# A change to a kernel

A Trainium2 kernel in raw Bass. Each change is traced through the code before it is run; then its result is given, and at the end why.

## The inputs

From the reference program:

~~~python
kernel_name = 'mk_conv_seq_d2_conv_nchw128_r2_e094ff'
~~~

The reference program's inputs, by name, type and shape:

~~~text
x: float32 [32, 64, 56, 56]
L0_conv_w1: float32 [64, 64, 3, 3]
L0_conv_gamma1: float32 [64]
L0_conv_beta1: float32 [64]
L0_conv_w2: float32 [64, 64, 3, 3]
L0_conv_gamma2: float32 [64]
L0_conv_beta2: float32 [64]
L1_conv_a: float32 [64]
L1_conv_b: float32 [64]
L1_conv_alpha_table: float32 [32, 8]
L1_conv_mix: float32 [64, 8]
L1_conv_id_gain: float32 [64]
L1_conv_bias: float32 [64]
~~~

## The kernel

This version passes the check below. Parts that the changes do not touch are left out, as marked.

~~~python
from contextlib import ExitStack
import concourse.bass as bass
from concourse import mybir
F32 = mybir.dt.float32
F16 = mybir.dt.float16
BF16 = mybir.dt.bfloat16
I32 = mybir.dt.int32
U16 = mybir.dt.uint16
ALU = mybir.AluOpType
ACT = mybir.ActivationFunctionType
AX = mybir.AxisListType
N, C, H, W = 32, 64, 56, 56
P = 2 * C
PAIRS = N // 2
PX = H * W
# ... lines 16 to 18 left out
ROWS = 7
TILE = ROWS * W
TILES = 4
# ... lines 22 to 32 left out
K = 32
R = 8
CHUNK = PX // 2
CHUNKS = 2 * PAIRS
SUB = CHUNK // 4
QUADS = 4
TABLES = 5
STEPS = 16
CENTRES = STEPS + 1
ANCHORS = CENTRES // 2 + 1
KNOTS = K + 2
T_NEAR, T_FAR, T_SQ, T_LIN, T_VAL = range(TABLES)
EDGE_QUADS = (0, 1)
MIDDLE_QUADS = (2, 3)
QUAD_ORDER = MIDDLE_QUADS + EDGE_QUADS
QUADS_OF = (QUAD_ORDER, QUAD_ORDER, EDGE_QUADS, EDGE_QUADS, EDGE_QUADS)
GROUP = 32
LIN = 6
AHEAD = 4
SHIFT = 192.0
# ... lines 53 to 57 left out
 MINUS_1, N_CST) = range(15)
BN1_S_HI, BN1_B_HI, VALUE_B = U_LO, U_HI, BN1_S
def wait_past(eng, sem, count):
    if not isinstance(count, int) or count > 0:
        eng.wait_ge(sem, count)
def in_front(eng, value):
    number = value if not hasattr(value, "offset") else value.offset * 4
# ... lines 65 to 70 stand in the diff
    with ExitStack() as ctx:
        def sb(name, shape, dt=F32):
            return ctx.enter_context(nc.sbuf_tensor(name, shape, dt))
        yout = [sb(f"yout{b}", [P, PX]) for b in range(2)]
        xin = [sb(f"xin{b}", [P, PX]) for b in range(2)]
        split = [[sb(f"split{b}{part}", [P, PX], F16) for part in range(2)] for b in range(2)]
        band_split = [[sb(f"band_split{b}{part}", [P, 2 * HB * W], F16) for part in range(2)] for b in range(2)]
# ... lines 78 to 83 left out
        rest = sb("mean_var_of_rest", [P, 2])
        apart2 = sb("between", [P, 2])
        mean2 = sb("mean2", [P, 2])
        tmp = sb("tmp", [P, 8])
        raw = [sb(f"w_raw{n}", [P, TAPS * C]) for n in range(2)]
        below = [sb(f"w_below{n}", [P, TAPS * C]) for n in range(2)]
# ... lines 90 to 98 stand in the diff
        bend = sb("bend", [P, 3, KNOTS + 1])
        coef = sb("coef", [P, 3, TABLES, CENTRES])
        step = sb("step", [P, 3, TABLES, STEPS])
        halves = sb("halves", [P, TABLES])
        dsel = sb("dsel", [P, 2, TABLES, QUADS])
        dhi16 = sb("dhi16", [P, 2, TABLES, QUADS], F16)
        dhi = sb("dhi", [P, 2, TABLES, QUADS])
        dlo = sb("dlo", [P, 2, TABLES, QUADS])
        acc = ctx.enter_context(nc.psum_tensor("acc", [P, 2 * TILES, BANK], F32))
        ps_mean = acc[:, 0, TILE:TILE + 2]
        ps_small = acc[:, 2 * TILES - 1, TILE:BANK]
        par, cst, thr = keep["par"], keep["cst"], keep["thr"]
# ... lines 111 to 113 left out
        small_loaded = sem("small_loaded")
        loaded = [sem(f"x_loaded{b}") for b in range(2)]
        stored = keep["y_stored"]
        early_loaded = sem("early_x_loaded")
        late_loaded = sem("late_x_loaded")
        early_hi = sem("early_hi_done")
        early_lo = sem("early_lo_done")
        halo_hi = sem("halo_hi_done")
        halo_lo = sem("halo_lo_done")
        w_chain = sem("w_chain")
        w_ready = sem("first_weights_ready")
# ... lines 125 to 130 stand in the diff
        steps_ready = sem("steps_ready")
        chain = sem("table_chain")
        normed = sem("normed")
        band_hi = sem("first_band_hi_done")
        band_lo = sem("first_band_lo_done")
        halo_chain = sem("halo_chain")
# ... lines 137 to 148 left out
        block = keep["block"]
# ... lines 150 to 168 left out
        def halo_row(t, band):
            own = slice(band * C, (band + 1) * C)
            row = HB - 1 if band == 0 else 0
            return bands(t)[own, :, row, :]
# ... lines 173 to 183 left out
        def _(sp):
            for first, end in EARLY_ROWS:
                sp.dma_start(xin[0][:, first * W:end * W], x[0][:, first * W:end * W]).then_inc(early_loaded, 16)
            for first, end in LATE_ROWS:
                sp.dma_start(xin[0][:, first * W:end * W], x[0][:, first * W:end * W]).then_inc(late_loaded, 16)
            sp.dma_start(xin[1][:, :], x[1]).then_inc(loaded[1], 16)
            for half in range(2):
# ... lines 191 to 199 stand in the diff
                return images[1][:, :, 0:W], images[0][:, :, CHUNK - W:CHUNK]
            def load(g, b, conv):
                if conv == 0:
                    parts = [(xin[b][:, :], x[g])]
                else:
                    below, above = halo_rows(y1[g - PAIRS])
                    parts = [(xin[b][:, :], y1[g - PAIRS]), (halo_of(halo[b], 0), below), (halo_of(halo[b], 1), above)]
                return [(to, in_front(sp, frm)) for to, frm in parts]
            def body(i, n, dst, conv):
                base = conv * PAIRS
                if n == 2 * half_rounds - 1:
                    for c in range(AHEAD):
                        px = slice(c % 2 * CHUNK, (c % 2 + 1) * CHUNK)
                        sp.wait_ge(stored[c // 2], 16 * (half_rounds + 1))
                        y_to, x_to = keep["opening"](c)
                        sp.dma_start(y_to[:, :], y2[c // 2][:, px]).then_inc(keep["y_loaded"][c], 16)
                        sp.dma_start(x_to[:, :], x[c // 2][:, px]).then_inc(keep["x_loaded"][c], 16)
                def load_after(g, b):
                    following = load(g + 2, b, conv)
                    used = in_front(sp, lo_late(g, conv))
                    sp.wait_ge(lo_done, used)
                    for to, frm in following:
                        sp.dma_start(to, frm).then_inc(loaded[b], 16)
                def store(g, b):
                    place = in_front(sp, dst[g - base])
                    done = in_front(sp, 2 * g + 2)
                    sp.wait_ge(evacuated, done)
                    sp.dma_start(place, yout[b][:, :]).then_inc(stored[b], 16)
# ... lines 228 to 234 left out
                for b in range(2):
                    if n == half_rounds - 1:
                        sp.wait_ge(lo_done, lo_late(2 * i + b, 0))
                        sp.wait_ge(stored[b], 16)
                        for to, frm in load(PAIRS + b, b, 1):
                            sp.dma_start(to, frm).then_inc(loaded[b], 16)
                    if b == 0 and is_last(n):
                        store(2 * i + 1, 1)
            rounds(sp, 0, lambda i, n: body(i, n, y1, 0))
            for b in range(2):
                sp.wait_ge(stored[b], 16 * half_rounds)
            rounds(sp, 1, lambda i, n: body(i, n, y2, 1))
        @block.gpsimd
        def _(pool):
            done = [0]
            def link(ins):
                done[0] += 1
                ins.then_inc(pool_chain, 1)
                pool.wait_ge(pool_chain, done[0])
            link(pool.memset(avg[:, :], 0.0))
            for base in (0, -C, C):
                link(pool.affine_select(out=avg[:, :], in_=avg[:, :], compare_op=ALU.not_equal, fill=0.5,
                                        base=base, pattern=[[-1, P]], channel_multiplier=1))
            pool.memset(tmp[:, 7:8], 0.0).then_inc(averaging_ready, 1)
            link(pool.memset(keep["ident"][:, :], 0.0))
            link(pool.affine_select(out=keep["ident"][:, :], in_=keep["ident"][:, :], compare_op=ALU.not_equal, fill=1.0,
                                    base=0, pattern=[[-1, P]], channel_multiplier=1))
# ... lines 262 to 276 stand in the diff
            link(pool.tensor_tensor(signs[1][:, :], signs[1][:, :], below[1][:, :], ALU.subtract))
            pool.wait_ge(w_chain, 2)
            for part in range(2):
                pool.tensor_scalar(w[1][part][:, :], signs[1][:, :], row_scale[:, part:part + 1],
                                   None, ALU.mult).then_inc(second_weights_ready, 1)
            pool.wait_ge(steps_ready, 1)
            for t in range(TABLES):
                for half in range(2):
                    for q in range(QUADS):
                        for part, d in enumerate((dhi, dlo)):
                            link(pool.tensor_scalar(keep["diag"][part][:, half, t, q, :], ident4[:, :],
                                                    d[:, half, t, q:q + 1], None, ALU.mult))
            keep["diag_ready"] = (pool_chain, done[0])
# ... lines 290 to 294 left out
        def _(act):
            def first_bands(b):
                act.wait_ge(bn_ready, 1)
                for n, (first, end) in enumerate(BAND_PIECES):
# ... lines 299 to 351 left out
            def convolve(conv):
# ... lines 353 to 362 left out
                act.activation(tmp[:, 2:3], tmp[:, 1:2], ACT.Sqrt).then_inc(root_ready, 1)
                act.wait_ge(bn_ready, conv + 1)
            for half in range(2):
                act.dma_start(raw[0][half * C:(half + 1) * C, :], wts[0]).then_inc(w_loaded[0], 16)
            act.wait_ge(w_chain, 1)
            act.activation(tmp[:, 5:6], row_scale[:, 0:1], ACT.Sqrt)
# ... lines 369 to 371 left out
        def _(dve):
            count = {w_chain: 0, chain: 0, tail: 0}
            def link(ins, of):
                count[of] += 1
                ins.then_inc(of, 1)
                dve.wait_ge(of, count[of])
            for part, scale in enumerate((SPLIT, 1.0)):
# ... lines 379 to 386 left out
            def lo_parts(g, b, conv):
                if conv == 1:
# ... lines 389 to 395 left out
                    dve.tensor_scalar(halo[b][:, :], halo[b][:, :], cst[:, BN1_S:BN1_S + 1], cst[:, BN1_B:BN1_B + 1],
                                      ALU.mult, ALU.add).then_inc(halo_chain, 1)
# ... lines 398 to 405 left out
                    for band in range(BANDS):
                        dve.wait_ge(halo_hi, 2 * so_far + band + 1)
                        dve.scalar_tensor_tensor(out=halo_row(band_split[b][1], band),
                                                 in0=halo_row(band_split[b][0], band), scalar=-SPLIT,
                                                 in1=halo_of(halo[b], band), op0=ALU.mult,
                                                 op1=ALU.add).then_inc(halo_lo, 1)
                    if split_up(g, conv):
                        for n, (first, end) in enumerate(BAND_PIECES):
                            dve.wait_ge(band_hi, n + 1)
                            dve.wait_ge(normed, n + 1)
                            for r in range(2):
                                dve.scalar_tensor_tensor(out=split_bands(b, 1, first, end)[:, r],
                                                         in0=split_bands(b, 0, first, end)[:, r], scalar=-SPLIT,
                                                         in1=x_bands(b, first, end)[:, r], op0=ALU.mult,
                                                         op1=ALU.add).then_inc(band_lo if n < 2 else lo_done, 1)
                        return
                    dve.wait_ge(hi_done, late(g) - 1)
                    for r in range(2):
                        image = xin[b][:, r * CHUNK:(r + 1) * CHUNK].rearrange("p (h w) -> p h w", h=BAND)
                        dve.scalar_tensor_tensor(out=band_inner(band_split[b][1])[:, r],
                                                 in0=band_inner(band_split[b][0])[:, r], scalar=-SPLIT, in1=image,
                                                 op0=ALU.mult, op1=ALU.add).then_inc(lo_done, 1)
                    return
                for early, first, end in pieces(g, conv):
# ... lines 430 to 435 left out
                    dve.scalar_tensor_tensor(out=inner(split[b][1], first, end), in0=inner(split[b][0], first, end),
                                             scalar=-SPLIT, in1=rows(xin[b], first, end), op0=ALU.mult,
                                             op1=ALU.add).then_inc(early_lo if early else lo_done, 1)
            def take_last_stats(g, base):
                for t in range(COUNTS):
                    k, r = divmod(t, 2)
                    dve.wait_ge(tile_done, TILES * g + k + 1)
                    dve.bn_stats(stats[:, COUNTS * (g - base) + t, :], acc[:, 2 * k + r, 0:TILE]).then_inc(counted, 1)
            def scaled_parameters():
                link(dve.tensor_scalar(par_hi[:, :], par[:, GAMMA1:BETA1 + 1], 1.0 / SPLIT, None, ALU.mult), chain)
            def most_of_stats(conv):
# ... lines 447 to 449 left out
                link(dve.tensor_scalar(most_scaled[:, 1:2], most_scaled[:, 1:2], EPS, None, ALU.add), tail)
            def take_stats(g, b, base):
                for t in range(COUNTS):
                    part, r, k = t // 4, t // 2 % 2, t // 4 * 2 + t % 2
                    dve.wait_ge(evacuated, 2 * g + 1 + part)
                    own = slice((r * TILES + k) * TILE, (r * TILES + k + 1) * TILE)
                    dve.bn_stats(stats[:, bass.ds(COUNTS * (g - base) + t, 1), :], yout[b][:, own]).then_inc(counted, 1)
# ... lines 457 to 460 left out
            def normalised_tables():
# ... lines 462 to 464 left out
                for to, at in ((0, 2), (1, 2), (K + 2, K + 1), (K + 3, K + 1)):
                    link(dve.tensor_copy(ctl[:, :, to:to + 1], ctl[:, :, at:at + 1]), chain)
                link(dve.tensor_reduce(amax[:, :], ctl[:, :, :], AX.X, ALU.max, apply_absolute_value=True), chain)
                link(dve.tensor_scalar(amax[:, :], amax[:, :], 1e-20, None, ALU.max), chain)
                link(dve.reciprocal(inv[:, :], amax[:, :]), chain)
                link(dve.tensor_scalar(inv[:, :], inv[:, :], WIDEN, None, ALU.mult), chain)
                link(dve.tensor_copy(col(INV_AMP), inv[:, 0:1]), chain)
                link(dve.tensor_scalar(col(AMP), amax[:, 0:1], 1 / WIDEN, None, ALU.mult), chain)
                for l in range(3):
                    link(dve.tensor_scalar(ctl[:, l, :], ctl[:, l, :], inv[:, l:l + 1], None, ALU.mult), chain)
            def coefficients():
                def knots(t, first, count, by):
                    return t[:, :, first:first + by * (count - 1) + 1:by]
                link(dve.memset(bend[:, :, :], 0.0), chain)
                link(dve.tensor_tensor(bend[:, :, 0:KNOTS], ctl[:, :, 0:KNOTS], ctl[:, :, 2:KNOTS + 2], ALU.add), chain)
                link(dve.scalar_tensor_tensor(out=bend[:, :, 0:KNOTS], in0=ctl[:, :, 1:KNOTS + 1], scalar=-2.0,
                                              in1=bend[:, :, 0:KNOTS], op0=ALU.mult, op1=ALU.add), chain)
                for start, first, count in ((0, 0, ANCHORS), (1, 4, ANCHORS - 1)):
                    at = slice(start, CENTRES, 2)
                    before, here, after = (knots(ctl, first + n, count, 4) for n in range(3))
                    value, slope, square = (coef[:, :, t, at] for t in (T_VAL, T_LIN, T_SQ))
                    link(dve.tensor_tensor(value, before, after, ALU.add), chain)
                    link(dve.scalar_tensor_tensor(out=value, in0=here, scalar=4.0, in1=value, op0=ALU.mult,
                                                  op1=ALU.add), chain)
                    link(dve.tensor_tensor(slope, after, before, ALU.subtract), chain)
                    link(dve.tensor_copy(square, knots(bend, first, count, 4)), chain)
                    link(dve.tensor_tensor(coef[:, :, T_NEAR, at], knots(bend, 1 + 2 * start, count, 4),
                                           square, ALU.subtract), chain)
                link(dve.tensor_tensor(coef[:, :, T_FAR, :], knots(bend, 0, CENTRES, 2), knots(bend, 2, CENTRES, 2),
                                       ALU.add), chain)
                link(dve.scalar_tensor_tensor(out=coef[:, :, T_FAR, :], in0=knots(bend, 1, CENTRES, 2), scalar=-2.0,
                                              in1=coef[:, :, T_FAR, :], op0=ALU.mult, op1=ALU.add), chain)
                for t, f in ((T_VAL, 1 / 6), (T_SQ, 1 / 2), (T_LIN, 1 / 2), (T_NEAR, 1 / 6), (T_FAR, 1 / 6)):
                    link(dve.tensor_scalar(coef[:, :, t, :], coef[:, :, t, :], f, None, ALU.mult), chain)
            def steps():
                for l in range(3):
                    link(dve.tensor_tensor(step[:, l, :, :], coef[:, l, :, 1:CENTRES], coef[:, l, :, 0:STEPS],
                                           ALU.subtract), chain)
                    signed = step[:, l, :, 0:STEPS:2]
                    link(dve.tensor_scalar(signed, signed, 0.5, None, ALU.mult), chain)
                signed = step[:, 0, :, 0:STEPS:2]
# ... lines 506 to 517 stand in the diff
                                  ALU.subtract).then_inc(steps_ready, 1)
            def position_constants():
                def col(c):
                    return cst[:, c:c + 1]
                half_k = (K - 1) / 2
                link(dve.tensor_scalar(col(U_S), par[:, SP_A:SP_A + 1], half_k * POINT, None, ALU.mult), chain)
                link(dve.tensor_scalar(col(U_FLOOR), par[:, SP_B:SP_B + 1], 1.0, half_k, ALU.add, ALU.mult), chain)
                link(dve.tensor_scalar(col(U_FLOOR), col(U_FLOOR), 1.0, POINT, ALU.add, ALU.mult), chain)
                link(dve.tensor_scalar(col(U_LO), col(U_FLOOR), 0.0, TOP, ALU.max, ALU.min), chain)
                rising = col(U_HI)
                link(dve.tensor_scalar(rising, col(U_S), 0.0, None, ALU.is_ge), chain)
                link(dve.tensor_scalar(tmp[:, 6:7], rising, TOP, None, ALU.mult), chain)
                link(dve.tensor_tensor(col(NEG_B2), col(U_LO), rising, ALU.mult), chain)
                link(dve.tensor_tensor(col(U_HI), tmp[:, 6:7], col(U_LO), ALU.max), chain)
                link(dve.tensor_copy(col(U_LO), col(NEG_B2)), chain)
            def position_bias():
# ... lines 534 to 536 left out
                link(dve.scalar_tensor_tensor(out=col(U_B), in0=col(U_S), scalar=col(BN2_B), in1=col(U_FLOOR),
                                              op0=ALU.mult, op1=ALU.add), tail)
            def norm(conv, s, gamma):
# ... lines 540 to 543 left out
                link(dve.scalar_tensor_tensor(out=mv[:, :], in0=rest[:, :], scalar=1 / PAIRS, in1=most_scaled[:, :],
                                              op0=ALU.mult, op1=ALU.add), tail)
                link(dve.scalar_tensor_tensor(out=square, in0=gap, scalar=(PAIRS - 1) / PAIRS ** 2, in1=gap,
                                              op0=ALU.mult, op1=ALU.mult), tail)
                dve.tensor_tensor(mv[:, 1:2], mv[:, 1:2], square, ALU.add).then_inc(stats_ready, 1)
                dve.wait_ge(mean_ready, conv + 1)
                dve.wait_ge(stats_ready, conv + 1)
                var, minus_mean = tmp[:, 1:2], mean2[:, 0:1]
                link(dve.tensor_tensor(tmp[:, 0:1], mv[:, 0:1], ps_mean[:, 0:1], ALU.subtract), tail)
                dve.scalar_tensor_tensor(out=var, in0=tmp[:, 0:1], scalar=tmp[:, 0:1], in1=ps_mean[:, 1:2],
                                         op0=ALU.mult, op1=ALU.add).then_inc(var_ready, 1)
# ... lines 555 to 557 left out
                root, r, t = tmp[:, 2:3], tmp[:, 3:4], tmp[:, 4:5]
                link(dve.reciprocal(r, root), tail)
                link(dve.scalar_tensor_tensor(out=t, in0=r, scalar=var, in1=r, op0=ALU.mult, op1=ALU.mult), tail)
                link(dve.tensor_scalar(t, t, -0.5, 1.5, ALU.mult, ALU.add), tail)
                scale, bias = cst[:, s:s + 1], cst[:, s + 1:s + 2]
                if conv == 0:
# ... lines 564 to 566 left out
                    dve.scalar_tensor_tensor(out=bias_hi, in0=minus_mean, scalar=scale_hi, in1=par_hi[:, 1:2],
                                             op0=ALU.mult, op1=ALU.add).then_inc(bn_ready, 1)
                link(dve.scalar_tensor_tensor(out=scale, in0=r, scalar=t, in1=par[:, gamma:gamma + 1],
                                              op0=ALU.mult, op1=ALU.mult), tail)
                dve.scalar_tensor_tensor(out=bias, in0=minus_mean, scalar=scale, in1=par[:, gamma + 1:gamma + 2],
                                         op0=ALU.mult,
                                         op1=ALU.add).then_inc(bn_plain_ready if conv == 0 else bn_ready, 1)
            for conv, (s, gamma) in enumerate(((BN1_S, GAMMA1), (BN2_S, GAMMA2))):
                base = conv * PAIRS
                lo_parts(base, 0, conv)
                def body(i, n):
                    lo_parts(2 * i + 1, 1, conv)
                    take_stats(2 * i, 0, base)
# ... lines 580 to 586 left out
                    if is_last(n):
                        most_of_stats(conv)
                        take_last_stats(2 * i + 1, base)
                    else:
                        take_stats(2 * i + 1, 1, base)
                    if n == 0:
                        scaled_parameters()
                        coefficients()
                    if n == half_rounds:
                        position_constants()
                rounds(dve, conv, body)
                norm(conv, s, gamma)
            position_bias()
# ... lines 600 to 608 stand in the diff
                for tap, part in TAP_PARTS:
                    if part not in parts:
                        continue
                    dy, dx = tap // 3 - 1, tap % 3 - 1
                    cols = slice(max(0, -dx), W - max(0, dx))
                    from_cols = slice(max(0, dx), W - max(0, -dx))
                    for r in range(2):
                        own = slice(r * C, (r + 1) * C)
                        for h in range(2):
# ... lines 618 to 623 left out
                            to = acc[h * C:(h + 1) * C, 2 * k + r, 0:TILE].rearrange("p (y x) -> p y x", y=ROWS)
                            mm = pe.matmul(to[:, top:end, cols], weights[part][own, tap * C:(tap + 1) * C],
                                           image[own, first + dy + top:first + dy + end, from_cols],
                                           start=(tap, part) == TAP_PARTS[0], stop=(tap, part) == TAP_PARTS[-1])
                return mm
# ... lines 629 to 691 left out
def spline(nc, sem, keep, y2, x, out):
    with ExitStack() as ctx:
        def sb(name, shape, dt=F32):
            return ctx.enter_context(nc.sbuf_tensor(name, shape, dt))
        place, lin = keep["zbuf"], keep["lin"]
        edge_mask = [[], []]
        for s in (1, 0):
            edge_mask[s] = [sb(f"edge_mask{s}{q}", [P, 4, CHUNK], BF16) for q in range(len(EDGE_QUADS))]
            if s == 1:
                cell = [sb(f"cell{b}", [P, CHUNK], BF16) for b in range(2)]
        cell4 = [sb(f"cell4{b}", [P, 4, CHUNK], BF16) for b in range(2)]
        middle_mask = [sb(f"middle_mask{q}", [P, 4, CHUNK], BF16) for q in range(len(MIDDLE_QUADS))]
        offset = [sb(f"offset{b}", [P, CHUNK], I32) for b in range(2)]
        poly = [sb(f"poly{b}", [P, CHUNK]) for b in range(2)]
        far = [sb(f"far{b}", [P, CHUNK]) for b in range(2)]
        far_sq = sb("far_sq", [P, CHUNK])
        dist_sq = sb("dist_sq", [P, CHUNK])
        tab = [ctx.enter_context(nc.psum_tensor(f"tab{s}", [P, 4, BANK], F32)) for s in range(2)]
        cst, par, thr, first = keep["cst"], keep["par"], keep["thr"], keep["first"]
        y_loaded, x_loaded = keep["y_loaded"], keep["x_loaded"]
        copied = [sem(f"cell_copied{b}") for b in range(2)]
        stored = [sem(f"out_stored{b}") for b in range(LIN)]
        x_added = sem("x_added")
        far_added = sem("far_part_added")
        scaled = sem("scaled")
        sum_ready = sem("sum_ready")
# ... lines 718 to 743 left out
        block = keep["block"]
# ... lines 745 to 748 left out
        def summed(c, t):
            return tab[(c + t) % 2][:, :, 0:SUB]
        def mask_of(c, q):
            return edge_mask[c % 2][EDGE_QUADS.index(q)] if q in EDGE_QUADS else middle_mask[MIDDLE_QUADS.index(q)]
        def dve_masks(c):
            return len(QUAD_ORDER) + c * len(MIDDLE_QUADS) if c >= 0 else 0
        def edge_masks(c):
            return max(c, 0) * len(EDGE_QUADS)
        def used(c, t):
            return TABLES * c + t + 1
        def image_half(t, c):
            return t[c // 2][:, (c % 2) * CHUNK:(c % 2 + 1) * CHUNK]
# ... lines 761 to 764 left out
        def half(t, h):
            return t[:, h * 2 * SUB:(h + 1) * 2 * SUB]
        def spread_half(h, s):
            return (cell4[0][:, 2 * s:2 * s + 2, h * 2 * SUB:(h + 1) * 2 * SUB].rearrange("p j (u x) -> p j u x", u=2),
                    tab[s][:, :, 0:SUB].rearrange("p (j u) x -> p j u x", u=2))
        def conv_buffers_free(eng):
            for b in range(2):
                eng.wait_ge(keep["y_stored"][b], 16 * PAIRS)
        @block.sync
        def _(sp):
            def load(c):
                if c < LIN:
                    sp.wait_ge(sum_ready, AHEAD)
                wait_past(sp, stored[c % LIN], 16 * (c // LIN))
                sp.dma_start(lin_of(c)[:, :], image_half(y2, c)).then_inc(y_loaded[c % LIN], 16)
            def spread(c):
# ... lines 781 to 789 stand in the diff
                sp.dma_start(image_half(out, c), lin_of(c)[:, :]).then_inc(stored[c % LIN], 16)
            conv_buffers_free(sp)
            spread(1)
            for c in range(CHUNKS):
                if c + 4 < CHUNKS:
                    load(c + 4)
                if c + 2 < CHUNKS:
                    spread(c + 2)
# ... lines 798 to 800 left out
            for half in range(2):
                own = slice(half * 2 * SUB, (half + 1) * 2 * SUB)
                sp.wait_ge(whole, CHUNKS + 2 * half + 1)
                sp.dma_start(dst[:, own], lin_of(c)[:, own]).then_inc(stored[c % LIN], 16)
            for b in range(LIN):
                sp.wait_ge(stored[b], 16 * (len(range(b, CHUNKS, LIN)) + (b == c % LIN)))
        @block.gpsimd
        def _(pool):
            def add_x(c):
                pool.wait_ge(scaled, c - AHEAD + 1)
                pool.dma_start(lin_of(c)[:, :], image_half(x, c), accum_op=ALU.add).then_inc(x_added, 16)
            def add_far(c):
                pool.wait_ge(far_part_ready, c + 1)
                pool.dma_start(lin_of(c)[:, :], far[c % 2][:, :], accum_op=ALU.add).then_inc(far_added, 16)
# ... lines 815 to 819 left out
        def _(act):
# ... lines 821 to 833 left out
            def cells(c):
# ... lines 835 to 839 left out
                upper = place[c % 2][:, :].bitcast(U16)[:, 1:2 * CHUNK:2]
                act.activation(cell[c % 2][:, :], upper, ACT.Identity, bias=cc(CELL_B),
                               scale=2.0 ** -9).then_inc(cell_ready, 1)
            def position_half(h):
                act.wait_ge(sum_ready if h else sum_half, 1)
                act.activation(half(place[0], h), half(lin_of(0), h), ACT.Identity, bias=cc(U_B),
                               scale=cc(U_S)).then_inc(place_ready if h else place_half, 1)
            def cells_half(h):
                act.wait_ge(fixed_ready if h else fixed_half, 1)
                upper = place[0][:, :].bitcast(U16)[:, h * 4 * SUB + 1:(h + 1) * 4 * SUB:2]
                act.activation(half(cell[0], h), upper, ACT.Identity, bias=cc(CELL_B),
                               scale=2.0 ** -9).then_inc(cell_ready if h else cell_half, 1)
            def take_spread(h, s):
                act.wait_ge(spread_ready, 2 * h + s + 1)
                to, frm = spread_half(h, s)
                act.activation(to, frm, ACT.Copy).then_inc(taken_by_act, 1)
            def distance(c):
                act.wait_ge(offset_ready, c + 1)
                wait_past(act, whole, c - 1)
                act.activation(poly[c % 2][:, :], offset[c % 2][:, :], ACT.Abs, scale=1 / POINT).then_inc(dist_ready, 1)
# ... lines 860 to 867 left out
            def distance_square(c):
# ... lines 869 to 871 left out
                act.activation(dist_sq[:, :], offset[c % 2][:, :], ACT.Square, scale=1 / POINT).then_inc(dist_sq_ready, 1)
            def edge(c, q):
                act.wait_ge(copied[c % 2], copies(c))
                wait_past(act, table_ready, TABLES * (c - 1))
                act.activation(mask_of(c, q)[:, :, :], cell4[c % 2][:, :, :], ACT.Sign,
                               bias=thr[:, q:q + 1]).then_inc(sign_mask_ready, 1)
# ... lines 878 to 893 left out
            for q in EDGE_QUADS:
                edge(1, q)
            distance(1)
            for c in range(1, CHUNKS):
# ... lines 898 to 906 left out
                if c + 1 < CHUNKS:
                    for q in EDGE_QUADS:
# ... lines 909 to 911 left out
        def _(dve):
            def total(c):
                dve.wait_ge(y_loaded[c], 16)
                dve.wait_ge(x_loaded[c], 16)
                y_in, x_in = keep["opening"](c)
                dve.scalar_tensor_tensor(out=lin[c][:, :], in0=y_in[:, :], scalar=cc(BN2_S), in1=x_in[:, :],
                                         op0=ALU.mult, op1=ALU.add).then_inc(sum_ready, 1)
            def total_half(h):
                dve.wait_ge(y_loaded[0], 16)
                dve.wait_ge(x_loaded[0], 16)
                y_in, x_in = keep["opening"](0)
                dve.scalar_tensor_tensor(out=half(lin[0], h), in0=half(y_in, h), scalar=cc(BN2_S), in1=half(x_in, h),
                                         op0=ALU.mult, op1=ALU.add).then_inc(sum_ready if h else sum_half, 1)
            def fixed_half_chunk(h):
                dve.wait_ge(place_ready if h else place_half, 1)
                dve.tensor_scalar(half(place[0], h).bitcast(I32), half(place[0], h), cc(U_LO), cc(U_HI), ALU.max,
                                  ALU.min).then_inc(fixed_ready if h else fixed_half, 1)
            def take_spread(h, s):
                dve.wait_ge(spread_ready, 2 * h + s + 1)
                to, frm = spread_half(h, s)
                dve.tensor_copy(to, frm).then_inc(taken_by_dve, 1)
            def value_constants():
                dve.tensor_scalar(cc(NEG_B2), cc(BN2_B), -1.0, None, ALU.mult).then_inc(constants, 1)
                dve.scalar_tensor_tensor(out=cc(VALUE_B), in0=par[:, ID_GAIN:ID_GAIN + 1], scalar=cc(BN2_B),
                                         in1=par[:, BIAS:BIAS + 1], op0=ALU.mult, op1=ALU.add).then_inc(constants, 1)
                dve.wait_ge(constants, 2)
                for name in ("first", "plain"):
                    base = keep[name][:, T_VAL:T_VAL + 1]
                    dve.scalar_tensor_tensor(out=base, in0=cc(VALUE_B), scalar=cc(INV_AMP), in1=base, op0=ALU.mult,
                                             op1=ALU.add).then_inc(constants, 1)
# ... lines 942 to 950 left out
            def offsets(c):
# ... lines 952 to 954 left out
                dve.tensor_scalar(offset[c % 2][:, :], place[c % 2][:, :].bitcast(I32), 5, 5,
                                  ALU.logical_shift_left, ALU.arith_shift_right).then_inc(offset_ready, 1)
            def middle(c, q):
                dve.wait_ge(copied[c % 2], copies(c))
                dve.wait_ge(middle_used, c)
                dve.tensor_scalar(mask_of(c, q)[:, :, :], cell4[c % 2][:, :, :], thr[:, q:q + 1], None,
                                  ALU.is_ge).then_inc(mask_ready, 1)
            def first_masks(h, quads):
                dve.wait_ge(taken_by_act, 2 * h + 1)
                dve.wait_ge(taken_by_dve, 1)
                own = slice(h * 2 * SUB, (h + 1) * 2 * SUB)
                for q in quads:
                    dve.tensor_scalar(mask_of(0, q)[:, :, own], cell4[0][:, :, own], keep["above"][:, q:q + 1],
                                      2.0 if q in EDGE_QUADS else 1.0, ALU.is_ge,
                                      ALU.mult).then_inc(mask_ready if h else mask_half, 1)
            def base(c, t):
                return (keep["plain"] if c == 0 else first)[:, t:t + 1]
            def near_cube(c):
                dve.wait_ge(far_ready, c + 1)
                dve.wait_ge(table_ready, used(c, T_NEAR))
                dve.scalar_tensor_tensor(out=quarters(poly[c % 2]), in0=summed(c, T_NEAR), scalar=base(c, T_NEAR),
                                         in1=quarters(poly[c % 2]), op0=ALU.add, op1=ALU.mult).then_inc(table_used, 1)
            def far_cube(c):
                dve.wait_ge(far_sq_ready, c + 1)
                dve.wait_ge(table_ready, used(c, T_FAR))
                dve.scalar_tensor_tensor(out=quarters(far[c % 2]), in0=summed(c, T_FAR), scalar=base(c, T_FAR),
                                         in1=quarters(far[c % 2]), op0=ALU.add, op1=ALU.mult).then_inc(table_used, 1)
# ... lines 982 to 986 left out
            def square(c):
                dve.wait_ge(dist_sq_ready, c + 1)
                dve.wait_ge(table_ready, used(c, T_SQ))
                dve.scalar_tensor_tensor(out=quarters(poly[c % 2]), in0=summed(c, T_SQ), scalar=base(c, T_SQ),
                                         in1=quarters(dist_sq), op0=ALU.add,
                                         op1=ALU.mult).then_inc(table_used, 1)
            def slope(c):
                dve.wait_ge(far_part_ready, c + 1)
                dve.wait_ge(table_ready, used(c, T_LIN))
                dve.scalar_tensor_tensor(out=quarters(far_sq), in0=summed(c, T_LIN), scalar=base(c, T_LIN),
                                         in1=quarters(offset[c % 2]), op0=ALU.add, op1=ALU.mult).then_inc(table_used, 1)
            def add_slope(c):
                dve.wait_ge(table_used, used(c, T_LIN))
                dve.scalar_tensor_tensor(out=poly[c % 2][:, :], in0=far_sq[:, :], scalar=1 / POINT,
                                         in1=poly[c % 2][:, :], op0=ALU.mult, op1=ALU.add).then_inc(slope_ready, 1)
            def value(c):
                dve.wait_ge(slope_ready, c + 1)
                dve.wait_ge(table_ready, used(c, T_VAL))
                dve.scalar_tensor_tensor(out=quarters(poly[c % 2]), in0=summed(c, T_VAL), scalar=base(c, T_VAL),
                                         in1=quarters(poly[c % 2]), op0=ALU.add, op1=ALU.add).then_inc(table_used, 1)
            def finish(c):
                dve.wait_ge(table_used, used(c, T_VAL))
                dve.wait_ge(far_added, 16 * (c + 1))
                dve.scalar_tensor_tensor(out=lin_of(c)[:, :], in0=poly[c % 2][:, :], scalar=cc(AMP),
                                         in1=lin_of(c)[:, :], op0=ALU.mult, op1=ALU.add).then_inc(whole, 1)
            def closing_quarters():
# ... lines 1013 to 1015 left out
                for sub in range(4):
                    own = slice(sub * SUB, (sub + 1) * SUB)
                    dve.wait_ge(table_ready, used(c, T_VAL) + sub)
                    dve.scalar_tensor_tensor(out=poly[c % 2][:, own], in0=summed(c, T_VAL)[:, sub, :],
                                             scalar=base(c, T_VAL), in1=poly[c % 2][:, own], op0=ALU.add,
                                             op1=ALU.add).then_inc(table_used, 1)
                    dve.wait_ge(table_used, used(c, T_VAL) + sub)
                    dve.scalar_tensor_tensor(out=lin_of(c)[:, own], in0=poly[c % 2][:, own], scalar=cc(AMP),
                                             in1=lin_of(c)[:, own], op0=ALU.mult, op1=ALU.add).then_inc(whole, 1)
# ... lines 1025 to 1030 left out
            first_masks(0, MIDDLE_QUADS)
            fixed(1)
            first_masks(0, EDGE_QUADS)
# ... lines 1034 to 1043 left out
            middle(1, MIDDLE_QUADS[0])
# ... lines 1045 to 1047 left out
            middle(1, MIDDLE_QUADS[1])
# ... lines 1049 to 1052 left out
            for c in range(1, CHUNKS):
# ... lines 1054 to 1060 left out
                if c + 1 < CHUNKS:
                    middle(c + 1, MIDDLE_QUADS[0])
                far_cube(c)
                far_part(c)
                if c + 1 < CHUNKS:
                    middle(c + 1, MIDDLE_QUADS[1])
# ... lines 1067 to 1073 left out
        def _(pe):
            def product(c, t, q, sub):
                for part in range(2):
                    for j in range(4):
                        mm = pe.matmul(tab[(c + t) % 2][j * GROUP:(j + 1) * GROUP, sub, 0:SUB],
                                       keep["diag"][part][:, j % 2, t, q, :],
                                       mask_of(c, q)[:, j, sub * SUB:(sub + 1) * SUB],
                                       start=(q == QUADS_OF[t][0] and part == 0),
                                       stop=(t != T_SQ and q == QUADS_OF[t][-1] and part == 1))
                return mm
            def add_near_part(c, sub):
                for j in range(4):
                    mm = pe.matmul(tab[(c + T_SQ) % 2][j * GROUP:(j + 1) * GROUP, sub, 0:SUB],
                                   keep["ident"][:, j * GROUP:(j + 1) * GROUP],
                                   poly[c % 2][:, sub * SUB:(sub + 1) * SUB], start=False, stop=True)
                return mm
            def spread_cells(h, s):
# ... lines 1091 to 1103 stand in the diff
                    for q in QUAD_ORDER:
                        pe.wait_ge(taken_by_act, 2)
                        pe.wait_ge(mask_ready if h else mask_half, QUAD_ORDER.index(q) + 1)
                        for sub in (2 * h, 2 * h + 1):
                            mm = product(0, T_NEAR, q, sub)
                mm.then_inc(table_ready, 1)
            def wait_for_mask(c, q):
                if q in EDGE_QUADS:
                    pe.wait_ge(sign_mask_ready, edge_masks(c - 1) + EDGE_QUADS.index(q) + 1)
                else:
                    pe.wait_ge(mask_ready, dve_masks(c - 1) + MIDDLE_QUADS.index(q) + 1)
            def table(c, t):
                wait_past(pe, table_used, used(c, t) - 2)
                if c == CHUNKS - 1 and t == T_VAL:
                    for sub in range(4):
                        for q in QUADS_OF[t]:
                            mm = product(c, t, q, sub)
                        mm.then_inc(table_ready, 1)
                    return
                for q in QUADS_OF[t]:
                    if t == 0:
                        wait_for_mask(c, q)
                    for sub in range(4):
                        mm = product(c, t, q, sub)
                    if t == T_FAR and q == MIDDLE_QUADS[-1]:
                        mm.then_inc(middle_used, 1)
                if t == T_SQ:
                    pe.wait_ge(table_used, used(c, T_NEAR))
                    for sub in range(4):
                        mm = add_near_part(c, sub)
                mm.then_inc(table_ready, 1)
            pe.wait_ge(*keep["diag_ready"])
# ... lines 1136 to 1144 left out
def build(nc, x, w1, w2, par_dram, mix_t, alpha_t, out):
    y1 = nc.dram_tensor("y1_scratch", (PAIRS, P, PX), F32).ap()
# ... lines 1147 to 1149 left out
    with ExitStack() as ctx:
        def sb(name, shape, dt=F32):
            return ctx.enter_context(nc.sbuf_tensor(name, shape, dt))
        def sem(name):
            return ctx.enter_context(nc.semaphore(name))
        keep = {
            "par": sb("par_sb", [P, N_PAR]),
            "cst": sb("cst", [P, N_CST]),
            "thr": sb("thr", [P, QUADS]),
            "ident": sb("ident", [P, P]),
            "first": sb("first", [P, TABLES]),
            "plain": sb("plain", [P, TABLES]),
            "above": sb("above", [P, QUADS]),
            "zbuf": [sb(f"zbuf{b}", [P, CHUNK]) for b in range(2)],
            "lin": [sb(f"lin{b}", [P, CHUNK]) for b in range(LIN)],
            "y_stored": [sem(f"y_stored{b}") for b in range(2)],
            "y_loaded": [sem(f"y_loaded{b}") for b in range(LIN)],
            "x_loaded": [sem(f"x_loaded_for_sum{b}") for b in range(AHEAD)],
            "diag": [sb(f"diag{i}", [P, 2, TABLES, QUADS, GROUP], F16) for i in range(2)],
        }
        keep["block"] = ctx.enter_context(nc.Block())
        keep["opening"] = lambda c: (keep["zbuf"][c], keep["lin"][c]) if c < 2 else (keep["lin"][c], keep["lin"][LIN + 1 - c])
        convolutions(nc, sem, keep, (w1, w2), par_dram, mix_t, alpha_t, x_pairs, y1, y2)
        spline(nc, sem, keep, y2, x_pairs, out_pairs)
def kernel(x, L0_conv_w1, L0_conv_gamma1, L0_conv_beta1, L0_conv_w2, L0_conv_gamma2, L0_conv_beta2,
           L1_conv_a, L1_conv_b, L1_conv_alpha_table, L1_conv_mix, L1_conv_id_gain, L1_conv_bias):
    import numpy as np
    import concourse.bacc as bacc
    from concourse.bass_utils import run_bass_kernel_spmd
    arrays = {
# ... lines 1180 to 1184 left out
        "mix_t": np.ascontiguousarray(np.asarray(L1_conv_mix).T),
# ... lines 1186 to 1193 left out
~~~

## The check

Each version is built for the chip and then run in the instruction-level simulator with its race detector on. The run must end, and the outputs must be finite and agree with the reference within bounds. A version can fail by a data race, a semaphore race, a deadlock, NaN or inf, wrong values, a read of memory that it has not written, or a refusal by the build. The simulator fills memory that was never written with NaN and refuses most reads of bytes that still belong to an earlier tile. The race detector takes semaphore waits and drains, with what follows from them, as order. Queue order serves between TensorE's matmuls and transposes, except in the row-tile case below; on another engine it does not order a compute instruction's write after an earlier compute instruction's read, whatever the distance. It also counts as data races, when nothing orders them, two engines on one PSUM bank and 32-partition quadrant, reads included; two matmuls from different row tiles of one tiling mode into one bank and quadrant; and two Pool instructions in which different Q7 cores both read or both write the same 16 partitions, the cores being counted from each operand's start partition. A wait on an engine's compute instruction covers its earlier compute instructions. Most reads of SBUF or PSUM bytes last written under another tensor's name are refused, padding included.

## Change 1, to the kernel above

~~~diff
--- before.py
+++ after.py
@@ -65,6 +65,8 @@
     if not isinstance(number, int):
         eng.to_reg(number)
     return value
+def by_group(t, step, first):
+    return bass.AP(t[:, :].tensor, t[:, first:first + 1].offset, [list(t[:, :].ap[0]), [step, GROUP], [0, 4]])
 def step_at(q, g):
     return 2 * (4 * (q % 2) + g) + (q in MIDDLE_QUADS)
 def convolutions(nc, sem, keep, wts, par_dram, mix_t, alpha_t, x, y1, y2):
@@ -90,9 +92,11 @@
         signs = [sb(f"w_signs{n}", [P, TAPS * C]) for n in range(2)]
         row_scale = sb("row_scale", [P, 2])
         mix_sb = sb("mix_sb", [R, P])
-        mix_by_group = sb("mix_by_group", [R, 2, P])
         alpha_sb = sb("alpha_sb", [R, K])
         ident4 = sb("ident4", [P, GROUP])
+        turn4 = sb("turn4", [P, GROUP])
+        turn = sb("turn", [P, 1])
+        of_group = sb("of_group", [P, 4])
         ctl = sb("ctl", [P, 3, K + 4])
         amax = sb("amax", [P, 3])
         inv = sb("inv", [P, 3])
@@ -125,6 +129,7 @@
         second_weights_ready = sem("second_weights_ready")
         pool_chain = sem("pool_chain")
         averaging_ready = sem("averaging_ready")
+        groups_ready = sem("groups_ready")
         table_ready = sem("table_ready")
         table_copied = sem("table_copied")
         tile_begun = sem("tile_begun")
@@ -191,9 +196,6 @@
                 sp.dma_start(raw[1][half * C:(half + 1) * C, :], wts[1]).then_inc(w_loaded[1], 16)
                 sp.dma_start(par[half * C:(half + 1) * C, :], par_dram).then_inc(small_loaded, 16)
                 sp.dma_start(mix_sb[:, half * C:(half + 1) * C], mix_t).then_inc(small_loaded, 16)
-                for g in range(4):
-                    sp.dma_start(mix_by_group[:, half, g * GROUP:(g + 1) * GROUP],
-                                 mix_t[:, half * GROUP:(half + 1) * GROUP]).then_inc(small_loaded, 16)
             sp.dma_start(alpha_sb[:, :], alpha_t).then_inc(small_loaded, 16)
             def halo_rows(t):
                 images = t.rearrange("(h c) (r x) -> h c r x", h=BANDS, r=2)
@@ -262,15 +264,14 @@
             link(pool.memset(ident4[:, :], 0.0))
             for g in range(4):
                 link(pool.affine_select(out=ident4[:, :], in_=ident4[:, :], compare_op=ALU.not_equal, fill=1.0,
-                                        base=-g * GROUP, pattern=[[-1, GROUP]], channel_multiplier=1))
+                                        base=-g, pattern=[[-4, GROUP]], channel_multiplier=1))
+            link(pool.memset(turn4[:, :], 0.0))
+            for g in range(1, 4):
+                link(pool.affine_select(out=turn4[:, :], in_=turn4[:, :], compare_op=ALU.not_equal, fill=4.0 * g,
+                                        base=-g, pattern=[[-4, GROUP]], channel_multiplier=1))
+            pool.memset(tmp[:, 6:7], 0.0).then_inc(groups_ready, 1)
             link(pool.memset(cst[:, CELL_B:CELL_B + 1], SHIFT - 0.5 + 2.0 ** -10))
             link(pool.memset(cst[:, MINUS_1:MINUS_1 + 1], -1.0))
-            for q in range(QUADS):
-                for g in range(4):
-                    above = SHIFT + 2 * (step_at(q, g) + 1)
-                    link(pool.memset(thr[g * GROUP:(g + 1) * GROUP, q:q + 1],
-                                     0.5 - above if q in EDGE_QUADS else above))
-                    link(pool.memset(keep["above"][g * GROUP:(g + 1) * GROUP, q:q + 1], above))
             pool.wait_ge(w_loaded[1], 32)
             link(pool.tensor_scalar(below[1][:, :], raw[1][:, :], 0.0, None, ALU.is_lt))
             link(pool.tensor_scalar(signs[1][:, :], raw[1][:, :], 0.0, None, ALU.is_gt))
@@ -506,12 +507,27 @@
                 link(dve.tensor_reduce(halves[:, :], signed, AX.X, ALU.add), chain)
                 link(dve.tensor_copy(keep["plain"][:, :], coef[:, 0, :, 0]), chain)
                 link(dve.tensor_tensor(keep["first"][:, :], keep["plain"][:, :], halves[:, :], ALU.add), chain)
+                dve.wait_ge(groups_ready, 1)
+                link(dve.tensor_reduce(turn[:, :], turn4[:, :], AX.X, ALU.add), chain)
+                for q in range(QUADS):
+                    lowest = SHIFT + 2 * (step_at(q, 0) + 1)
+                    link(dve.tensor_scalar(keep["above"][:, q:q + 1], turn[:, :], lowest, None, ALU.add), chain)
+                    if q in EDGE_QUADS:
+                        link(dve.tensor_scalar(thr[:, q:q + 1], turn[:, :], -1.0, 0.5 - lowest, ALU.mult, ALU.add), chain)
+                    else:
+                        link(dve.tensor_scalar(thr[:, q:q + 1], turn[:, :], lowest, None, ALU.add), chain)
+                for g in range(4):
+                    link(dve.tensor_scalar(of_group[:, g:g + 1], turn[:, :], 4.0 * g, None, ALU.is_equal), chain)
                 for half in range(2):
-                    for g in range(4):
-                        own = slice(g * GROUP, (g + 1) * GROUP)
-                        for odd, quads in enumerate((EDGE_QUADS, MIDDLE_QUADS)):
-                            link(dve.tensor_copy(dsel[own, half, :, quads[0]:quads[1] + 1],
-                                                 step[own, 1 + half, :, 2 * g + odd:STEPS:8]), chain)
+                    for odd, quads in enumerate((EDGE_QUADS, MIDDLE_QUADS)):
+                        to = dsel[:, half, :, quads[0]:quads[1] + 1]
+                        for g in range(4):
+                            frm = step[:, 1 + half, :, 2 * g + odd:STEPS:8]
+                            if g == 0:
+                                link(dve.tensor_scalar(to, frm, of_group[:, g:g + 1], None, ALU.mult), chain)
+                            else:
+                                link(dve.scalar_tensor_tensor(out=to, in0=frm, scalar=of_group[:, g:g + 1], in1=to,
+                                                              op0=ALU.mult, op1=ALU.add), chain)
                 link(dve.tensor_copy(dhi16[:, :, :, :], dsel[:, :, :, :]), chain)
                 link(dve.tensor_copy(dhi[:, :, :, :], dhi16[:, :, :, :]), chain)
                 dve.tensor_tensor(dlo[:, :, :, :], dsel[:, :, :, :], dhi[:, :, :, :],
@@ -600,9 +616,9 @@
         @block.tensor
         def _(pe):
             def spline_tables():
-                pe.wait_ge(small_loaded, 13 * 16)
+                pe.wait_ge(small_loaded, 5 * 16)
                 pe.wait_ge(evacuated, 2)
-                for l, mix in enumerate((mix_sb[:, :], mix_by_group[:, 0, :], mix_by_group[:, 1, :])):
+                for l, mix in enumerate((mix_sb[:, :], by_group(mix_sb, 1, 0), by_group(mix_sb, 1, GROUP))):
                     mm = pe.matmul(ps_small[:, l * K:(l + 1) * K], mix, alpha_sb[:, :], start=True, stop=True)
                 mm.then_inc(table_ready, 1)
             def taps(b, weights, conv, k, parts):
@@ -781,9 +797,10 @@
                 sp.wait_ge(cell_ready, c + 1)
                 wait_past(sp, mask_ready, dve_masks(c - 2))
                 wait_past(sp, sign_mask_ready, edge_masks(c - 2))
-                for g in range(4):
-                    for j in range(4):
-                        sp.dma_start(cell4[c % 2][g * GROUP:(g + 1) * GROUP, j, :],
+                for turn in range(4):
+                    for g in range(4):
+                        j = (g + turn) % 4
+                        sp.dma_start(cell4[c % 2][g:P:4, j, :],
                                      cell[c % 2][j * GROUP:(j + 1) * GROUP, :]).then_inc(copied[c % 2], 16)
             def store(c):
                 sp.wait_ge(whole, c + 1)
@@ -1091,13 +1108,11 @@
                 pe.wait_ge(cell_ready if h else cell_half, 1)
                 if h:
                     pe.wait_ge(taken_by_dve if s else taken_by_act, 1)
-                ones = keep["ident"][:, :].bitcast(BF16)
                 for j in (2 * s, 2 * s + 1):
                     for u in range(2):
-                        for g in range(4):
-                            mm = pe.matmul(tab[s][g * GROUP:(g + 1) * GROUP, 2 * (j % 2) + u, 0:SUB],
-                                           ones[:, 2 * GROUP * j + 1:2 * GROUP * (j + 1):2],
-                                           cell[0][:, (2 * h + u) * SUB:(2 * h + u + 1) * SUB], start=True, stop=True)
+                        mm = pe.matmul(tab[s][:, 2 * (j % 2) + u, 0:SUB],
+                                       by_group(keep["ident"][:, :].bitcast(BF16), 2, 2 * GROUP * j + 1),
+                                       cell[0][:, (2 * h + u) * SUB:(2 * h + u + 1) * SUB], start=True, stop=True)
                 mm.then_inc(spread_ready, 1)
             def first_table():
                 for h in range(2):
~~~

### Trace

**Step 1. The hunks in order.**
- A new helper `by_group(t, step, first)` builds an access pattern: dim 0 of `t`, then `[step, 32]`, then `[0, 4]`.
- SBUF: `mix_by_group` goes; `turn4`, `turn` and `of_group` come in.
- A new semaphore `groups_ready`.
- SP: eight loads on `small_loaded` go.
- Pool: `ident4` is interleaved, `turn4` is built, `tmp[:, 6:7]` is set with an increment of `groups_ready`, and the memsets of `thr` and `above` go.
- DVE `steps()`: makes `turn`, `above`, `thr`, `of_group`, and `dsel` by masked sums.
- PE `spline_tables`: the wait falls to 5 * 16, with new stationary operands.
- SP `spread`: destination `cell4[c % 2][g:P:4, j, :]`, reordered.
- PE `spread_cells`: one 128-column matmul in place of four 32-column ones.

**Step 2. `by_group` indices.** Free position 4m+g reads element `first + step*m`. For `mix_sb`, first 0: output partition 4m+g gets mix column m; with first 32, column 32+m. The old layout gave partition 32g+m the same columns. `mix_sb` is [8, 128], filled by two loads of 64 columns, so columns 0..63 are written. For the bitcast identity, first = 64j+1 and step 2: the last index at j=3 is 193+62 = 255, inside 256. An odd 16-bit index is the upper half of an fp32, which is 1.0 in bf16 where the identity is 1. Output partition 4m+g therefore receives `cell[0]` row 32j+m.

**Step 3. Is the operand legal?** Dim 0 is copied from the tensor, so it steps exactly one row, as the Trainium skill's SBUF page demands of compute engines. Later dims step inside the row: 32 by 4 = 128 columns, the full stationary width. A repeat of 0 is on a read. The odd bf16 start is 2-byte aligned, which that page allows. The bf16 load now has 128 weights and may take fast weight load; the TensorE page gives a column-step range of -1,023 to 1,024, and steps 2 and 0 lie inside. It does not say how chunks are cut from a two-level pattern. The chunks of 32 positions each cover eight whole m values, so nothing found contradicts the operand. The helper takes tensor and offset from the same view `t`, bitcast included; that the view carries its dtype in `.tensor` is not shown and stays a small risk.

**Step 4. `small_loaded`.** Old count: two halves of (1 par + 1 mix + 4 groups) = 12, plus alpha = 13. New: 2 * 2 + 1 = 5, total 80. `pe.wait_ge(small_loaded, 5 * 16)` needs every load, so no partial count can satisfy it. Any other wait on this semaphore would be in lines left out; none printed remains.

**Step 5. Pool.** `ident4`: `base=-g, pattern=[[-4, GROUP]]` gives p - g - 4m, zero at p = 4m+g, filled with 1.0. Four passes mark every partition once. `turn4`: zeroed, then g = 1..3 fill 4g at the same spots; each row's sum is 4*(p mod 4): p=0 gives 0, p=70 gives 8, p=127 gives 12. Each is linked with a wait on `pool_chain`, so no Pool instruction overtakes across cores. The following `pool.memset(tmp[:, 6:7], 0.0)` issues after those waits and alone increments `groups_ready`, so value 1 implies that `turn4` is complete. Its neighbour, the memset of `cst`, touches other bytes on the same partition split. `keep["diag_ready"]` takes `done[0]`, which recounts itself.

**Step 6. Can `tmp[:, 6:7]` race?** DVE writes it in `position_constants` at `n == half_rounds`. DVE waits for `groups_ready` in `steps()`. The call to `steps()` is in left-out lines. `coefficients()` at n == 0 makes its input, and a gap at lines 580 to 586 precedes the `position_constants` call in the body. Were the call later than `position_constants`, two writes would be unordered except through other waits. Pool also increments `second_weights_ready` after the memset; conv 1 consumes the second weights, and DVE at `n == half_rounds` already takes statistics of conv 1 through `evacuated`. The wait by PE on `second_weights_ready` is not printed, but those weights are Pool's product and must be awaited there. The chain Pool, PE, evacuation, DVE orders the memset before the write. Other columns of `tmp` are different bytes. No race follows.

**Step 7. Does the new DVE wait deadlock?** Before the `groups_ready` increment, Pool's printed waits are only on its own `pool_chain`; the wait on `w_loaded[1]` and the one on `steps_ready` come later. No cycle forms.

**Step 8. Thresholds.** `step_at(q, g)` = `step_at(q, 0)` + 2g, so above = 192 + 2*(step_at(q,0)+1) + 4g, equal to `lowest + turn`. For q=3, g=3: step 15, above 224; lowest is 192+2*10 = 212, plus 12 = 224. Edge `thr` = -turn + 0.5 - lowest = 0.5 - above. For q=0, g=2: step 4, above 202; 194 + 8 = 202, so -201.5 in both forms. All are exact in fp32. The fp32 immediates match the VectorE pages.

**Step 9. Who orders `thr` and `above` for readers?** Both are now written by DVE with chain waits, before `steps_ready`. Pool waits on `steps_ready` and then builds `diag`. ACT's `edge` waits for `copied`, whose DMA waits for `cell_ready`, which rests on DVE's `fixed` and `sum_ready`, later on the DVE queue. A wait on an engine's compute instruction covers its earlier compute instructions. DVE's own reads in `first_masks` and `middle` follow the chain waits. Closed.

**Step 10. `dsel`.** `of_group[:, g]` is 1.0 where turn == 4g, else 0. For odd=0, g=3: source indices 6 and 14, equal to `step_at(0,3)` and `step_at(1,3)`. For odd=1, g=0: 1 and 9, equal to `step_at(2,0)` and `step_at(3,0)`. Shapes are [P, 5, 2] on both sides. At g == 0 `tensor_scalar` writes without reading `to`, so no unwritten bytes enter; the later passes add in place with identical patterns. The `step` rows of all partitions are written, so the zero products are finite. Products by 1 and sums with 0 keep the values. Each is linked, so the next read has its semaphore, which the DRAIN warning requires. All inputs start at partition 0, avoiding the different-quadrant hang.

**Step 11. `diag` and products.** `diag[p, ..., m]` = d[p] at p = 4m+g. The product for group j sums the four partitions 4m..4m+3, each holding channel 32j+m's cell against its own threshold. Layer 1 + j%2 holds mix column 32*(j%2)+m, matching the channel within its image. The output goes to partition 32j+m, as before.

**Step 12. `spread` DMAs.** `g:P:4` gives 32 partitions, g, g+4 ... 124+g. Row 4m+g gets `cell` row 32j+m, the same as step 2. Turn 0 has j=g; turn 3, g=3 has j=2; sixteen pairs (g, j) occur once each, so 16 * 16 = 256 increments remain and `copies(c)` is unaffected. The partition stepping is in dim 0, where the DMA page says the DGE takes it. Destinations are disjoint rows or columns, so unordered DMAs do not overlap in bytes. The previous use of `cell4` is protected by the unchanged mask waits.

**Step 13. `spread_cells` PSUM.** Banks are 2*(j%2)+u: s=0 uses j 0,1 and banks 0..3 of `tab[0]`; s=1 likewise in `tab[1]`. Each bank has one matmul with `start=True` over all four quadrants and 392 columns, inside 512. The removed four wrote the same bytes. `taken_by_act` and `taken_by_dve` still guard h=1. K is 128 throughout, so there are no distinct row tiles. `spread_ready` counts one per call, as before.

**Step 14. Weighing.** Space shrinks by 1024 bytes against small additions. Layout, thresholds, tables and both spreading paths agree on partition 4m+g. The riskiest new access is the bf16 repeated-column stationary read through `by_group(keep["ident"][:, :].bitcast(BF16), 2, 2 * GROUP * j + 1)`; the line `[list(t[:, :].ap[0]), [step, GROUP], [0, 4]]` keeps it to one row step and in bounds. The residual doubt is how the builder accepts that operand. The forecast is that the version passes.

Verdict before the run: it passes the check (chance of passing: 83 in 100).

### Result

The version was refused by the build.

~~~text
AssertionError: matmul: the stationary operand (lhsT) lowers to [[128, 8], [1, 32], [0, 4]], which must be a [K, M] pattern with exactly one free dimension (got 3 dims including the partition dim); slice or rearrange lhsT so its free dims merge (the compiler back end: "RHS AP can only have one free dimension")
  line 182, in rounds: body(first, first)
  line 700, in body: conv_pair(2 * i + b, b, w[conv], conv)
  line 691, in conv_pair: spline_tables()
  line 622, in spline_tables: mm = pe.matmul(ps_small[:, l * K:(l + 1) * K], mix, alpha_sb[:, :], start=True, stop=True)
~~~

## Trying a fix

The message refuses the stationary operand [[128, 8], [1, 32], [0, 4]]. The 8 rows are R, and [1, 32], [0, 4] come from `[step, GROUP], [0, 4]` in `by_group`, which the change introduced. They cannot merge, because the column advances only after four repeats, while lhsT takes one free dimension. Step 3 called this legal. `spread_cells` has the same slip with [2, 32], [0, 4]. A repair can store the repeated columns contiguously. Pool can copy the mix before it increments `groups_ready`. The spreading matrix needs 512 BF16 columns, 1024 bytes, and the spline's printed tensors and `keep` already take about 212,800 bytes of the about 208 KiB usable. It therefore borrows `edge_mask[1][1]`, unused until `edge(1, 1)`, which must wait for all four `spread_ready` increments.

~~~diff
--- before.py
+++ after.py
@@ -66,6 +66,6 @@
         eng.to_reg(number)
     return value
-def by_group(t, step, first):
-    return bass.AP(t[:, :].tensor, t[:, first:first + 1].offset, [list(t[:, :].ap[0]), [step, GROUP], [0, 4]])
+def by_group(t, count):
+    return bass.AP(t[:, :].tensor, t[:, 0:1].offset, [list(t[:, :].ap[0]), [1, count], [0, 4]])
 def step_at(q, g):
     return 2 * (4 * (q % 2) + g) + (q in MIDDLE_QUADS)
@@ -93,4 +93,5 @@
         row_scale = sb("row_scale", [P, 2])
         mix_sb = sb("mix_sb", [R, P])
+        mix_by_group = sb("mix_by_group", [R, 2 * P])
         alpha_sb = sb("alpha_sb", [R, K])
         ident4 = sb("ident4", [P, GROUP])
@@ -270,4 +271,6 @@
                 link(pool.affine_select(out=turn4[:, :], in_=turn4[:, :], compare_op=ALU.not_equal, fill=4.0 * g,
                                         base=-g, pattern=[[-4, GROUP]], channel_multiplier=1))
+            pool.wait_ge(small_loaded, 5 * 16)
+            link(pool.tensor_copy(mix_by_group[:, :].rearrange("r (x g) -> r x g", g=4), by_group(mix_sb, 2 * GROUP)))
             pool.memset(tmp[:, 6:7], 0.0).then_inc(groups_ready, 1)
             link(pool.memset(cst[:, CELL_B:CELL_B + 1], SHIFT - 0.5 + 2.0 ** -10))
@@ -618,6 +621,7 @@
             def spline_tables():
                 pe.wait_ge(small_loaded, 5 * 16)
+                pe.wait_ge(groups_ready, 1)
                 pe.wait_ge(evacuated, 2)
-                for l, mix in enumerate((mix_sb[:, :], by_group(mix_sb, 1, 0), by_group(mix_sb, 1, GROUP))):
+                for l, mix in enumerate((mix_sb[:, :], mix_by_group[:, 0:P], mix_by_group[:, P:2 * P])):
                     mm = pe.matmul(ps_small[:, l * K:(l + 1) * K], mix, alpha_sb[:, :], start=True, stop=True)
                 mm.then_inc(table_ready, 1)
@@ -889,4 +893,5 @@
                 act.activation(dist_sq[:, :], offset[c % 2][:, :], ACT.Square, scale=1 / POINT).then_inc(dist_sq_ready, 1)
             def edge(c, q):
+                act.wait_ge(spread_ready, 4)
                 act.wait_ge(copied[c % 2], copies(c))
                 wait_past(act, table_ready, TABLES * (c - 1))
@@ -941,4 +946,8 @@
                                          op0=ALU.mult, op1=ALU.add).then_inc(sum_ready if h else sum_half, 1)
             def fixed_half_chunk(h):
+                if not h:
+                    conv_buffers_free(dve)
+                    dve.tensor_copy(edge_mask[1][1][:, 0, 0:4 * P].rearrange("p (x g) -> p x g", g=4),
+                                    by_group(keep["ident"], P))
                 dve.wait_ge(place_ready if h else place_half, 1)
                 dve.tensor_scalar(half(place[0], h).bitcast(I32), half(place[0], h), cc(U_LO), cc(U_HI), ALU.max,
@@ -1112,5 +1121,5 @@
                     for u in range(2):
                         mm = pe.matmul(tab[s][:, 2 * (j % 2) + u, 0:SUB],
-                                       by_group(keep["ident"][:, :].bitcast(BF16), 2, 2 * GROUP * j + 1),
+                                       edge_mask[1][1][:, 0, j * P:(j + 1) * P],
                                        cell[0][:, (2 * h + u) * SUB:(2 * h + u + 1) * SUB], start=True, stop=True)
                 mm.then_inc(spread_ready, 1)
~~~

Every stationary operand now has one unit-step free dimension of 128 columns. `groups_ready` orders Pool's mix copy before PE, and the chain `fixed_half`, `cell_half` orders DVE's matrix before the spreads. The borrowed bytes overlie `yout[1]`, which `y_stored` guards. The `mix_by_group` buffer returns 1024 bytes to the convolution phase only. Risks are a left-out ACT order that makes the new wait in `edge` deadlock, and a second fault that the build refusal hid. Chance of passing: 77 in 100.

The patched version passed the check.

The run confirms that the stored operands build and pass; the patched version was not run on a chip. The patch cures the fault. It gives up reading the repeats in place, and DVE now waits for all `y_stored` before `fixed_half`. The forecast's "Every stationary operand now has one unit-step free dimension of 128 columns" is false: `weights` slices have 64, `diag` and `ident` slices 32. No run tested the wait in `edge` alone.

## Why change 1 failed

The builder's message gives the deciding rule: the free dims of a matmul's stationary operand must merge into exactly one. Before the change `mix_by_group[:, 0, :]` held its repeats as 128 stored columns, and the strided `ones` slice kept a single free dim because four 32-column matmuls made the repeats.

On a chip. The build refuses this version, so no program exists and nothing reaches a chip.

The trace in hindsight. Step 3 went wrong. It asked whether the operand is legal and answered with the partition rule, the 128-column width, alignment and the fast-weight-load step range. None of these limits how many free dims a stationary operand may have. It then concluded "nothing found contradicts the operand", which rests on the absence of a rule. Step 14 left open how the builder accepts the bf16 operand, yet forecast a pass.

The printed code offered a contrast. `weights[part][own, tap * C:(tap + 1) * C]` and `keep["diag"][part][:, j % 2, t, q, :]` have a single free dim. `by_group` was the first printed stationary operand with two that cannot merge. Step 3 also weighed mainly the bf16 use, whereas the build met the fp32 use in `spline_tables` first. The index and value arithmetic of steps 2, 8 and 10 holds, and the patched version keeps the same mapping to partition 4m+g.

To carry over. When a change gives a matmul a hand-built or repeated stationary operand, write out its free dims and check that they merge into one, since the builder's message demands exactly one for lhsT. A [step, n] with a nonzero step, followed by [0, r], does not merge when n and r are both above 1.
